# A change to a kernel

A Trainium2 kernel in raw Bass. Each change is traced through the code before it is run; then its result is given, and at the end why.

## The inputs

From the reference program:

~~~python
kernel_name = 'mk_recurrent_d1_jaxref_r4_c70a21'
~~~

The reference program's inputs, by name, type and shape:

~~~text
L0_attn_x: float32 [4, 1024, 256]
L0_attn_W_q: float32 [256, 256]
L0_attn_W_k: float32 [256, 256]
L0_attn_W_v: float32 [256, 256]
L0_attn_W_o: float32 [256, 256]
L0_ffn_wqkv: float32 [2, 256, 1536]
L0_ffn_q_scale: float32 [2, 64]
L0_ffn_k_scale: float32 [2, 64]
L0_ffn_wo: float32 [2, 512, 256]
L0_ffn_ln_g: float32 [2, 256]
L0_ffn_ln_b: float32 [2, 256]
L0_ffn_w1: float32 [2, 256, 1364]
L0_ffn_b1: float32 [2, 1364]
L0_ffn_w2: float32 [2, 682, 256]
L0_ffn_b2: float32 [2, 256]
~~~

## The kernel

This version passes the check below. Parts that the changes do not touch are left out, as marked.

~~~python
import numpy as np
import concourse.bass as bass
from concourse import mybir
from contextlib import ExitStack
F32 = mybir.dt.float32
F32R = mybir.dt.float32r
BF16 = mybir.dt.bfloat16
ALU = mybir.AluOpType
ACT = mybir.ActivationFunctionType
AX = mybir.AxisListType
P = 128
D = 256
KD = D // P
BATCH, SEQ = 4, 1024
TOK = BATCH * SEQ
TILES = TOK // P
TPB = SEQ // P
SUP = 4
SUPERS = TILES // SUP
ST_ROWS = BATCH * (SEQ + 1)
CH, CD = 16, 16
GH = 4
CG = CH // GH
# ... lines 24 to 30 left out
LAYERS = 2
# ... lines 32 to 35 left out
HC = 6
# ... lines 37 to 42 left out
ONE = 1
# ... lines 44 to 51 left out
def stack_transfers(K, QKP, VA, n, u):
    qs, ks, vin, _, _ = K.stacks
    parts = QKP[n].rearrange("(z h d) c s -> z c d h s", z=2, h=GH)
    out = []
    for r, (a, k) in enumerate(PAIRS):
# ... lines 57 to 64 stand in the diff
        mine = []
        def sem(name):
            mine.append(c.enter_context(nc.semaphore(name)))
            return mine[-1]
        wst, whi, wlo = (t[:, :, 0:768] for t in W.weights)
        xin = sb("p1_xin", [P, 2, SUP, D], F32)
        stt = sb("p1_stt", [P, 2, SUP, 6], F32)
        mv = sb("p1_mv", [P, 2, SUP, 2], F32)
        ve = sb("p1_ve", [P, 2, SUP], F32)
        rstd = sb("p1_rstd", [P, 2, SUP], F32)
        xn = sb("p1_xn", [P, 2, SUP, D], F32)
        thi = sb("p1_thi", [P, 2, KD, SUP * P], F32R)
        tlo = sb("p1_tlo", [P, 2, KD, SUP * P], F32R)
        parts = sb("p1_parts", [P, CG, 3, SUP * P], BF16)
        rest = sb("p1_rest", [P, CG, SUP * P], F32)
        vst = sb("p1_vst", [P, 2, CG, SUP, GH * CD], F32)
        pT = ps("p1_pT", [P, KD, 512], F32)
# ... lines 82 to 88 stand in the diff
        xn_stored, part_stored, v_stored = K.stored
        t_ready, t_hi, t_lo = sem("p1_t_ready"), sem("p1_t_hi"), sem("p1_t_lo")
        q_ready, part0, rest_ready, part1, part2 = (
            sem("p1_q_ready"), sem("p1_part0"), sem("p1_rest_ready"), sem("p1_part1"), sem("p1_part2"))
        v_ready, v_copied = sem("p1_v_ready"), sem("p1_v_copied")
        x_t = x.rearrange("(s n p) d -> s p n d", n=SUP, p=P)
        va_t = VA.rearrange("b g p (f n) c -> b f p g n c", f=2)
        block = c.enter_context(nc.Block())
        def steps(e, first, step):
            first()
            for s in range(SUPERS):
                step(s, s % 2, s // 2, s == SUPERS - 1)
        @block.sync
        def _(sp):
# ... lines 103 to 109 stand in the diff
            def store_xn(s, j, it):
                sp.wait_ge(xn_ready, ONE + s + 1)
                row = s * SUP * P + it + 1
                sp.dma_start(X[bass.ds(row, SUP * P), :].rearrange("(n p) d -> p n d", p=P),
                             xn[:, j]).then_inc(xn_stored[j], 16)
            def rest_of(s, j, it):
                for g in range(CG):
                    sp.wait_ge(part2, ONE + CG + s * CG + g + 1)
                    sp.dma_start(QKP[it * CG + g, :, :, j * 512:(j + 1) * 512],
                                 parts[:, g]).then_inc(part_stored[g], 16)
                    if g == 1 and s + 1 < SUPERS:
                        rows_of(s + 1, 1 - j)
                sp.wait_ge(v_copied, ONE + 2 + s * 2 + 2)
                sp.dma_start(va_t[it, j], vst[:, j]).then_inc(v_stored[j], 16)
            def first_group(turn):
                if turn == 0:
                    sp.wait_ge(part_stored[0], ONE + 2 * 16)
                    for i in range(2):
                        sp.wait_ge(v_stored[i], ONE + 16)
                share = -(-LOADS // FIRST_TURNS)
                for transfer in stack_transfers(K, QKP, VA, 0, 0)[turn * share:(turn + 1) * share]:
# ... lines 131 to 138 stand in the diff
                    first_group(s - FIRST_AT)
            steps(sp, lambda: rows_of(0, 0), step)
            for j in range(2):
                sp.wait_ge(xn_stored[j], ONE + 16 * SUPERS // 2)
            sp.wait_ge(K.zeroed, 32)
        @block.gpsimd
        def _(pool):
# ... lines 146 to 153 left out
            pool.sem_inc(part2, CG)
            def rstd_of(s, j):
                pool.wait_ge(mv_ready, ONE + (s + 1) * SUP)
                pool.sem_inc(K.passed, 1)
                pool.tensor_scalar(ve[:, j], mv[:, j, :, 1], 1e-5, None, ALU.add).then_inc(ve_ready, 1)
                pool.wait_ge(ve_ready, ONE + s + 1)
                pool.tensor_tensor(rstd[:, j], ve[:, j], K.mhalf[:, 0:SUP], ALU.pow).then_inc(rstd_ready, 1)
            def step(s, j, it, final):
                for g in range(CG):
                    pool.wait_ge(part1, ONE + s * CG + g + 1)
                    pool.tensor_tensor(parts[:, g, 2], rest[:, g], parts[:, g, 1],
# ... lines 165 to 170 stand in the diff
                pool.wait_ge(masked, ONE + 6)
                pool.affine_select(out=K.later[:, 512 - P:512], in_=K.later[:, 512 - P:512], compare_op=ALU.is_ge,
                                   fill=NEG, base=0, pattern=[[-1, P]], channel_multiplier=1).then_inc(masked, 1)
# ... lines 174 to 183 left out
                                       base=0, pattern=[[1, P]], channel_multiplier=-1).then_inc(masked, 1)
            def first():
                rstd_of(0, 0)
# ... lines 187 to 194 stand in the diff
            act.wait_ge(w_loaded, ONE + 32)
            act.activation(whi[:, :, :], wst[:, :, :], ACT.Copy).then_inc(w_hi, 1)
# ... lines 197 to 212 stand in the diff
            start_at_one(dve, mine + K.stacks[4] + K.stored + K.att_stored)
# ... lines 214 to 222 stand in the diff
                    dve.bn_aggr(mv[:, j, n], stt[:, j, n]).then_inc(mv_ready, 1)
            def normalise(s, j, it):
# ... lines 225 to 231 stand in the diff
                dve.wait_ge(t_hi, ONE + s + 1)
                dve.tensor_tensor(tlo[:, j], pT[:, :, :], thi[:, j].bitcast(F32), ALU.subtract).then_inc(t_lo, 1)
            def first():
                moments(0, 0, 0)
                normalise(0, 0, 0)
                dve.wait_ge(w_hi, ONE + 1)
                dve.tensor_tensor(wlo[:, :, :], wst[:, :, :], whi[:, :, :].bitcast(F32), ALU.subtract).then_inc(w_split, 1)
# ... lines 239 to 247 stand in the diff
                    dve.tensor_tensor(rest[:, g], pQ[:, g], parts[:, g, 0], ALU.subtract).then_inc(rest_ready, 1)
                    if g == CG - 2 and s + 2 < SUPERS:
# ... lines 250 to 261 stand in the diff
            def transposes(s, j):
                if s == 0:
                    pe.wait_ge(K.made, 6)
                pe.wait_ge(xn_ready, ONE + s + 1)
                pe.wait_ge(t_lo, ONE + s)
                for k in range(KD):
                    for n in range(SUP):
                        ins = pe.transpose(pT[:, k, n * P:(n + 1) * P], xn[:, j, n, k * P:(k + 1) * P], K.ident[:, :])
                ins.then_inc(t_ready, 1)
            def first():
                transposes(0, 0)
                pe.wait_ge(w_split, ONE + 1)
            def step(s, j, it, final):
                pe.wait_ge(t_lo, ONE + s + 1)
                for g in range(CG):
                    pe.wait_ge(rest_ready, ONE + s * CG + g + 1)
                    ws = slice(g * P, (g + 1) * P)
                    terms = [(w, t, k) for k in range(KD) for w, t in ((whi, thi), (whi, tlo), (wlo, thi))]
                    for i, (w, t, k) in enumerate(terms):
                        ins = pe.matmul(pQ[:, g], w[:, k, ws], t[:, j, k], start=i == 0, stop=i == len(terms) - 1)
                    ins.then_inc(q_ready, 1)
                    if g == CG - 2 and not final:
                        transposes(s + 1, 1 - j)
                for n in range(SUP):
                    v, o = n // 2, n % 2
                    if o == 0:
                        pe.wait_ge(v_copied, ONE + s * 2 + v + 1)
# ... lines 289 to 292 left out
                    if o == 1:
                        ins.then_inc(v_ready, 1)
            steps(pe, first, step)
def phase_causal(nc, K, W, X, QKP, VA, AO, wqkv):
    ITERS = BATCH * CG
    RING = 3
    MAXJOBS = [(h, i, ch) for i in range(TPB - 1, -1, -1) for h in range(GH) for ch in range(1 + i // 4)]
    NJ = len(MAXJOBS)
    PER = [6, 3, 6, 3, 6, 4, 5, 3, 3, 0, 0, 0]
    EARLY = {9: (0, 4), 10: (4, 6), 11: (6, 9)}
    PLACES = [(2, 3), (2, 6), (2, 3), (0, 1), (2, 4), (0, 3), (2, 3), (1, 7), (3, 8), (3, 3), (5, 5), (2, 6)]
    NEARLY = max(end for _, end in EARLY.values())
# ... lines 305 to 334 left out
        half, j = STEPS[k]
        q0 = max(half * HALF, j * P)
        return q0, (half + 1) * HALF - q0
    with ExitStack() as c:
        sb = lambda n, s, d: c.enter_context(nc.sbuf_tensor(n, s, d))
        ps = lambda n, s, d: c.enter_context(nc.psum_tensor(n, s, d))
        mine = []
        def sem(name):
            mine.append(c.enter_context(nc.semaphore(name)))
            return mine[-1]
# ... lines 345 to 358 left out
        ones = sem("ca_ones")
        shifted = [sem(f"ca_shifted{i}") for i in range(SLOTS)]
        ring_full, ring_free = sem("ca_ring_full"), sem("ca_ring_free")
        min_done, hi_done, split_done = sem("ca_min_done"), sem("ca_hi_done"), sem("ca_split_done")
        s_ready, p_ready, pv_done = sem("ca_s_ready"), sem("ca_p_ready"), sem("ca_pv_done")
# ... lines 364 to 369 stand in the diff
            first()
            for n in range(ITERS):
                step(n, n % SLOTS, n // SLOTS, n > 0, min(ITERS - 1 - n, 2))
        @block.gpsimd
        def _(pool):
# ... lines 375 to 380 left out
            def spread(u, it):
                pool.wait_ge(loaded[u % SLOTS], ONE + (it + 1 + u // SLOTS) * LOADS * 16)
                pool.sem_inc(K.passed, 1)
# ... lines 384 to 386 left out
            def step(n, u, it, started, more):
                for i, k in enumerate(DIAGONAL):
# ... lines 389 to 392 left out
                    for pair in range(2):
                        p = pr[:, k % 2, pair, :, 0:P]
                        pool.wait_ge(p_ready, ONE + 2 + n * 2 * NSTEP + 2 * k + pair + 1)
                        pool.sem_inc(K.passed, 1)
# ... lines 397 to 400 left out
        def _(sp):
            def load(n, u):
                xn_stored, part_stored, v_stored = K.stored
                sp.wait_ge(part_stored[n % CG], ONE + (n // CG + 1) * 2 * 16)
                for i in range(2):
                    sp.wait_ge(v_stored[i], ONE + (n // CG + 1) * 16)
                for transfer in stack_transfers(K, QKP, VA, n, u):
                    sp.dma_start(*transfer).then_inc(loaded[u], 16)
            def place_shift(u, jobs):
                sp.wait_ge(ring_free, ONE + RING + jobs)
                for part in range(2):
                    sp.dma_start(qs[SHIFT_ROW + part:SHIFT_ROW + part + 1, u, :, :],
                                 shift[part * GH:(part + 1) * GH, :]).then_inc(shifted[u], 16)
            def store(n, half, jobs):
                sp.wait_ge(ring_free, ONE + RING + jobs)
                sp.dma_start(ao_t[n // CG, half, n % CG], att[:, half].rearrange("p t h d -> p t (h d)"))\
                  .then_inc(att_stored[half], 16)
            def first():
                for n in range(1, SLOTS):
# ... lines 420 to 426 stand in the diff
                    sp.wait_ge(s_ready, ONE + n * 2 * NSTEP)
                    load(n - 1 + SLOTS, (u - 1) % SLOTS)
                for job, kind, half in sum(at, []):
                    if kind == "out":
                        store(n - half, half, n * RJ + job + 1)
                    elif kind == "shift":
                        place_shift((u + 1) % SLOTS, n * RJ + job + 1)
            run(sp, first, step)
            store(ITERS - 1, 1, (ITERS - 1) * RJ + NJ + 3)
        @block.tensor
        def _(pe):
            def ring(job, n):
                pe.wait_ge(ring_free, ONE + n * RJ + job + 1)
                return pR[job % RING]
            def maxima(idx, n, u, job):
                h, i, ch = MAXJOBS[idx]
                k0 = ch * 512
                w = min((i + 1) * P - k0, 512)
                bank = ring(*job)
                pe.matmul(bank[:, 0:w], qs[0:SHIFT_ROW, u, h, i * P:(i + 1) * P],
                          ks[0:SHIFT_ROW, u, h, k0:k0 + w], start=True, stop=True).then_inc(ring_full, 1)
            def load_wait(u, it):
                pe.wait_ge(loaded[u % SLOTS], ONE + (it + 1 + u // SLOTS) * LOADS * 16)
            def turn_shift(n, job):
                pe.wait_ge(split_done, ONE + n + 1)
                view = ring(*job)[0:2 * GH, :].bitcast(BF16)
                for i in range(TPB):
                    ins = pe.transpose(view[:, i * P:(i + 1) * P], nms[:, i].rearrange("p a h -> p (a h)"),
                                       K.identb[:, :])
                ins.then_inc(ring_full, 1)
# ... lines 457 to 482 left out
            def turn_out(n, half, job):
# ... lines 484 to 487 left out
                ins.then_inc(ring_full, 1)
            def first():
# ... lines 490 to 499 stand in the diff
                    for job, kind, which in jobs:
                        if kind == "max":
                            maxima(which, n + 1, (u + 1) % SLOTS, (job, n))
                        elif kind == "early":
                            if which == 0:
                                load_wait(u + 2, it)
                            maxima(which, n + 2, (u + 2) % SLOTS, (job, n))
                        elif kind == "shift":
                            turn_shift(n + 1, (job, n))
# ... lines 509 to 513 left out
                for k in range(NSTEP):
# ... lines 515 to 521 left out
                    elif started:
# ... lines 523 to 526 left out
            turn_out(ITERS - 1, 1, (NJ + 2, ITERS - 1))
        @block.scalar
        def _(act):
# ... lines 530 to 540 left out
                        copy_out(n, 0)
                        if 0 <= n - SPLIT_AT < 3:
                            qkv_high(act, W, 0, n - SPLIT_AT)
# ... lines 544 to 555 stand in the diff
                jb, n = job
                dve.wait_ge(ring_full, ONE + n * RJ + jb + 1)
                if ch * 512 + w == (i + 1) * P:
                    dve.sem_inc(K.passed, 1)
                    dve.tensor_tensor_reduce(masked[:, jb % RING, 0:w], pR[jb % RING][:, 0:w], later[:, 512 - w:512],
                                             -1.0, BIG, ALU.add, ALU.min, mx[:, i, h, ch:ch + 1])\
                       .then_inc(ring_free, 1)
                else:
                    dve.tensor_reduce(mx[:, i, h, ch:ch + 1], pR[jb % RING][:, 0:w], AX.X, ALU.max,
                                      negate=True).then_inc(ring_free, 1)
            def split(n, jobs_before):
                dve.wait_ge(ring_free, ONE + RING + jobs_before)
                dve.tensor_tensor(nm[:, :, :], mx[:, :, :, 0], mx[:, :, :, 1], ALU.min).then_inc(min_done, 1)
                dve.wait_ge(min_done, ONE + n + 1)
                dve.tensor_copy(nms[:, :, 0], nm[:, :, :]).then_inc(hi_done, 1)
                dve.wait_ge(hi_done, ONE + n + 1)
                dve.tensor_tensor(nms[:, :, 1], nm[:, :, :], nms[:, :, 0], ALU.subtract).then_inc(split_done, 1)
            def take_shift(job):
                jb, m = job
                dve.wait_ge(ring_full, ONE + m * RJ + jb + 1)
                dve.tensor_copy(shift[:, :], pR[jb % RING][0:2 * GH, :].bitcast(BF16)).then_inc(ring_free, 1)
            def take_out(n, half, job):
                jb, m = job
                dve.wait_ge(ring_full, ONE + m * RJ + jb + 1)
                v = pR[jb % RING][:, :].rearrange("p (t h c) -> p t h c", t=SUP, h=GH)
                dve.reciprocal(rec[:, half], v[:, :, :, CD]).then_inc(rec_done, 1)
                dve.wait_ge(rec_done, ONE + n * 2 + half + 1)
                dve.wait_ge(att_stored[half], ONE + n * 16)
                dve.tensor_tensor(att[:, half], v[:, :, :, 0:CD],
                                  rec[:, half, :, :, None].broadcast_to([P, SUP, GH, CD]),
                                  ALU.mult).then_inc(ring_free, 1)
            def first():
# ... lines 588 to 596 stand in the diff
                    if kind == "early":
                        take_max(which, (job, n))
                    elif kind == "max":
                        take_max(which, (job, n))
                        if which == NJ - 1:
                            split(n + 1, n * RJ + job + 1)
                    elif kind == "shift":
                        dve.wait_ge(shifted[u], ONE + (it + 1) * 2 * 16)
                        take_shift((job, n))
                    else:
                        take_out(n - which, which, (job, n))
            dve.sem_inc(ring_free, RING)
            run(dve, first, step)
            take_out(ITERS - 1, 1, (NJ + 2, ITERS - 1))
def load_row(sp, W, layer, X, w, j):
    r0 = stage_row(2 * layer, w)
    sp.dma_start(W.xt[:, j], X[bass.ds(r0, P), :]).then_inc(W.sems["x_loaded"][j], 16)
    sp.dma_start(W.hs[:, j], X[bass.ds(r0 - 1, P), P:D]).then_inc(W.sems["x_loaded"][j], 16)
def load_rows(sp, W, layer, X):
    for w in range(4):
        load_row(sp, W, layer, X, w, w)
# ... lines 618 to 622 left out
def qkv_high(act, W, layer, z):
    st, hi, _ = (t[:, :, z * INNER:(z + 1) * INNER] for t in W.weights)
    act.wait_ge(W.sems["qkv_loaded"][z], ONE + (layer + 1) * 16)
    act.activation(hi, st, ACT.Copy).then_inc(W.sems["w_hi"], 1)
def split_qkv(e, W, layer, z):
    st, hi, lo = (t[:, :, z * INNER:(z + 1) * INNER] for t in W.weights)
    e.wait_ge(W.sems["w_hi"], ONE + 4 * layer + z + 1)
    e.tensor_tensor(lo, st, hi.bitcast(F32), ALU.subtract).then_inc(W.sems["w_split"], 1)
# ... lines 631 to 638 left out
    half = slice(3 * P * part, (3, WHOLE)[part] * P)
# ... lines 640 to 642 left out
def phase_window(nc, K, W, F, layer, X, wqkv, wo, qk_scales, w1, ln_g, ln_b, b1):
# ... lines 644 to 648 left out
    S = W.sems
    g0 = layer * NW
# ... lines 651 to 657 left out
    def blocks(j):
# ... lines 659 to 668 left out
    with nc.Block() as block:
        @block.sync
        def _(sp):
            def load(w, j, it):
                load_row(sp, W, layer, X, w, j % 4)
            if layer:
                for i in range(2):
                    sp.wait_ge(F.sems["x2_stored"][i], ONE + layer * (SUPERS // 2) * 16)
# ... lines 677 to 688 left out
            def start_feed():
                HA = WHOLE * P
                sp.wait_ge(S["w_split"], ONE + 4 * layer + 4)
                sp.sem_inc(K.passed, 1)
                sp.wait_ge(F.sems["cleared"], ONE + 2 * layer + 1)
                sp.sem_inc(K.passed, 1)
# ... lines 695 to 703 left out
                sp.sem_inc(K.passed, 1)
# ... lines 705 to 864 left out
        def _(dve):
            def split(i, lo, st, hi):
                dve.wait_ge(S["w_hi"], ONE + 4 * layer + i + 1)
                dve.tensor_tensor(lo, st, hi.bitcast(F32), ALU.subtract).then_inc(S["w_split"], 1)
            def lo_of(w, j, it):
                dve.wait_ge(S["t_hi"], ONE + g0 + w + 1)
                dve.tensor_tensor(tlo[:, j % 2], pX[:, 3, 0:D].rearrange("p (k t) -> p k t", k=KD),
                                  thi[:, j % 2].bitcast(F32), ALU.subtract).then_inc(S["t_lo"], 1)
# ... lines 873 to 891 left out
            def maxima(w, j, it, hf):
                dve.wait_ge(S["s_ready"], ONE + 2 * (g0 + w) + hf + 1)
                dve.sem_inc(K.passed, 1)
                keys = len(blocks(j)) * P
                for n in range(4 * hf, 4 * hf + 4):
                    ins = dve.tensor_tensor_reduce(sm[:, n, 0:keys], pS[:, n // 2, n % 2, 0:keys], masks[:, j % 2, 0:keys],
                                                   -1.0, BIG, ALU.add, ALU.min, nmax[:, n:n + 1])
                ins.then_inc(S["max_ready"], 1)
            def normalise(w, j, it, hf):
                dve.wait_ge(S["exp_done"], ONE + 2 + 2 * (g0 + w) + hf + 1)
                dve.reciprocal(rsum[:, 4 * hf:4 * hf + 4], sums[:, 4 * hf:4 * hf + 4]).then_inc(S["rsum_ready"], 1)
                dve.wait_ge(S["rsum_ready"], ONE + 2 * (g0 + w) + hf + 1)
                keys = len(blocks(j)) * P
                for h in range(4 * hf, 4 * hf + 4):
                    ins = dve.tensor_scalar(pn[:, h, 0:keys], pe_[:, h, 0:keys], rsum[:, h:h + 1], None, ALU.mult)
                ins.then_inc(S["pn_ready"], 1)
# ... lines 908 to 1130 left out
def phase_feed(nc, K, W, F, layer, X, wqkv, w2, b2, AO, x, woc, out):
# ... lines 1132 to 1135 left out
     ahi, alo, xb, x2, pT, pH, pO) = F.tensors
    w1_st, w1_hi, w1_lo = W.weights
    S = F.sems
    g0 = layer * NS
# ... lines 1140 to 1160 left out
    with nc.Block() as block:
        @block.sync
        def _(sp):
# ... lines 1164 to 1173 left out
            def load_x(s, j):
                sp.dma_start(xr[:, j], X[bass.ds(row(2 * layer + 1, s), N), :].rearrange("(n p) d -> p n d", p=P))\
                  .then_inc(S["x_loaded"][j], 16)
# ... lines 1177 to 1208 left out
            if closing:
                sp.wait_ge(S["w_split"], ONE + 4 * layer + 4)
                sp.dma_start(wo_st, woc.rearrange("(k p) n -> p k n", p=P)).then_inc(O.wo_loaded, 16)
                for i in range(2):
                    sp.wait_ge(K.att_stored[i], ONE + BATCH * CG * 16)
# ... lines 1214 to 1240 left out
        def _(pool):
            pool.memset(w2_st[:, HC - 1], 0.0).then_inc(S["cleared"], 1)
            def rstd_of(s, j):
                pool.wait_ge(S["mv_ready"], ONE + (g0 + s + 1) * SUP)
                pool.sem_inc(K.passed, 1)
                pool.tensor_scalar(ve[:, j], mv[:, j, :, 1], 1e-5, None, ALU.add).then_inc(S["ve_ready"], 1)
                pool.wait_ge(S["ve_ready"], ONE + g0 + s + 1)
                pool.tensor_tensor(rstd[:, j], ve[:, j], K.mhalf[:, 0:SUP], ALU.pow).then_inc(S["rstd_ready"], 1)
            def add_b2(s, j, it):
                pool.wait_ge(S["x_loaded"][j], ONE + (layer * (NS // 2) + it + 1) * 16)
# ... lines 1251 to 1284 left out
        def _(act):
            def turned(s, j):
# ... lines 1287 to 1292 left out
                act.activation(thi[j][:, :, :], hf[:, :, :], ACT.Copy).then_inc(S["t_hi"], 1)
            def gelus(s, j, midway=lambda: None):
                for ch in range(HC):
                    if ch == HC // 2:
                        midway()
                    u = (g0 + s) * HC + ch
                    act.wait_ge(S["g_ready"], ONE + u + 1)
                    act.wait_ge(S["act_ready"], ONE + u + 1)
                    rows = slice(0, P) if ch < WHOLE else slice(GATE_ROW, GATE_ROW + TAIL)
                    act.activation(gl[rows, ch % 2], pH[rows, ch % 2, 1], ACT.Gelu, bias=b1g[rows, ch:ch + 1])\
# ... lines 1303 to 1308 stand in the diff
                act.wait_ge(O.turned, ONE + s + 1)
                for k in range(KD):
                    ins = act.activation(a_hi(s)[k], pT[:, k], ACT.Copy)
                ins.then_inc(O.hi, 1)
            def silus(s):
                act.wait_ge(S["x2_ready"], ONE + 2 + SUP * (g0 + s + 1))
                act.wait_ge(O.prod_ready, ONE + s * 2)
# ... lines 1316 to 1323 stand in the diff
                if within(s, 0) is not None:
                    gelus(s, j)
                if s == 1:
                    turned(s + 1, 1 - j)
                if not closing and s == L:
                    act.wait_ge(S["g_ready"], ONE + (g0 + NS) * HC)
                    for z in range(3):
                        qkv_high(act, W, layer + 1, z)
                if closing and s == 1:
                    act.wait_ge(O.wo_loaded, ONE + 16)
                    act.activation(O.wo_hi[:, :, :], wo_st, ACT.Copy).then_inc(O.wo_split, 1)
# ... lines 1335 to 1343 left out
            if closing:
                for n in range(SUP):
                    act.wait_ge(S["x2_ready"], ONE + 2 + SUP * (g0 + L) + n + 1)
                    act.activation(by_tile(gate[1], n), x2[:, L % 2, n], ACT.Silu).then_inc(O.gate_ready, 1)
        @block.vector
        def _(dve):
            def stats(s, j, it, half):
                dve.wait_ge(S["h_loaded"][j], ONE + (layer * (NS // 2) + it + 1) * 32)
                for n in range(2 * half, 2 * half + 2):
                    dve.bn_stats(stt[:, j, n], hh[:, j, n]).then_inc(S["stats"], 1)
            def means(s, j):
                dve.wait_ge(S["stats"], ONE + (g0 + s) * SUP + SUP)
                dve.sem_inc(K.passed, 1)
                for n in range(SUP):
                    dve.bn_aggr(mv[:, j, n], stt[:, j, n]).then_inc(S["mv_ready"], 1)
            def normalise(s, j, half):
                dve.wait_ge(S["rstd_ready"], ONE + g0 + s + 1)
                for n in range(2 * half, 2 * half + 2):
                    ins = dve.tensor_scalar(hn[j][:, n], hh[:, j, n], mv[:, j, n, 0:1], rstd[:, j, n:n + 1],
                                            ALU.subtract, ALU.mult)
                if half:
                    ins.then_inc(S["hn_ready"], 1)
            def lo_of(s, j):
                dve.wait_ge(S["t_hi"], ONE + g0 + s + 1)
                dve.tensor_tensor(tlo[j][:, :, :], hf[:, :, :], thi[j][:, :, :].bitcast(F32), ALU.subtract).then_inc(S["t_lo"], 1)
# ... lines 1369 to 1381 left out
            def tail_low(s, j):
                u = (g0 + s) * HC + WHOLE
                rows = slice(GATE_ROW, GATE_ROW + TAIL)
                dve.wait_ge(S["a_hi"], ONE + u + 1)
                dve.tensor_tensor(ahi[rows, j, WHOLE], af[rows, WHOLE % 2], ahi[rows, j, WHOLE].bitcast(F32),
                                  ALU.subtract).then_inc(S["tail_lo"], 1)
# ... lines 1388 to 1410 left out
            def residual(s, j, it):
                dve.wait_ge(S["xb_ready"], ONE + g0 + s + 1)
                if closing:
                    dve.wait_ge(O.gate_ready, ONE + max(s - 1, 0))
# ... lines 1415 to 1420 stand in the diff
                        tail_low(s + 1, 1 - j)
                    if not closing and s == L - 1 and n:
                        split_qkv(dve, W, layer + 1, n - 1)
# ... lines 1424 to 1432 left out
                    dve.tensor_tensor(x2[:, j, n], pO[:, n % 2, 0:D], xb[:, j, n], ALU.add).then_inc(S["x2_ready"], 1)
                if closing and s == L:
                    closing_tile(2)
# ... lines 1436 to 1451 stand in the diff
                stats(1, 1, 0, half)
            means(1, 1)
            for half in range(2):
# ... lines 1455 to 1476 stand in the diff
                       .then_inc(O.wo_split, 1)
                if closing and s == NS:
# ... lines 1479 to 1482 left out
        def _(pe):
# ... lines 1484 to 1492 left out
            def up(s, j, midway=lambda: None):
                pe.wait_ge(S["t_lo"], ONE + g0 + s + 1)
                for ch in range(HC):
                    if ch == HC // 2:
                        midway()
                    u = (g0 + s) * HC + ch
# ... lines 1499 to 1516 left out
            def attend(s):
                pe.wait_ge(O.lo_ready, ONE + s + 1)
                if s == L - 1:
                    pe.wait_ge(S["act_ready"], ONE + 2 + (g0 + NS) * HC)
# ... lines 1521 to 1529 left out
            def down(s, j):
                for n in range(SUP):
# ... lines 1532 to 1540 left out
                    pe.wait_ge(S["tail_lo"], ONE + g0 + s + 1)
# ... lines 1542 to 1549 left out
            pe.wait_ge(S["w_split"], ONE + 4 * layer + 1)
            def midway():
                pe.wait_ge(S["w_split"], ONE + 4 * layer + 3)
                turn(1, 1)
            up(0, 0, midway)
            def step(s, j, it):
                if s > 1 and within(s, 1) is not None:
                    turn(s + 1, 1 - j)
                if within(s, 0) is not None:
                    up(s, j, lambda: turn_a(s - 2) if closing and s >= 2 else None)
                    if s == 1:
                        turn(s + 1, 1 - j)
                        pe.wait_ge(S["w_split"], ONE + 4 * layer + 4)
# ... lines 1563 to 1570 left out
def start_at_one(e, sems):
    for s in sems:
        for x in (s if isinstance(s, list) else [s]):
            e.sem_inc(x, ONE)
# ... lines 1575 to 1579 left out
    W.tensors = (
        sb("wo_st", [P, KI, D], F32), sb("wo_hi", [P, KI, D], F32R), sb("wo_lo", [P, KI, D], F32R),
        sb("scales", [P, 4, LD], F32), sb("tab", [P, TPB, 4, LD], F32),
        W.xt, W.hs,
        sb("thi", [P, 2, KD, P], F32R), sb("tlo", [P, 2, KD, P], F32R),
        sb("qk", [P, 2, 2 * INNER], F32), sb("sq", [P, 2 * INNER], F32),
# ... lines 1586 to 1596 left out
    F.b1a, F.b1g = sb("b1a", [P, HC], F32), sb("b1g", [P, HC], F32)
    F.lng, F.lnb = sb("lng", [P, KD], F32), sb("lnb", [P, KD], F32)
    F.stt, F.mv = sb("stt", [P, 2, SUP, 6], F32), sb("mv", [P, 2, SUP, 2], F32)
    F.ve, F.rstd = sb("ve", [P, 2, SUP], F32), sb("rstd", [P, 2, SUP], F32)
    F.hn, F.hf = sb("hn0", [P, SUP, D], F32), sb("hf", [P, KD, N], F32)
    F.thi, F.tlo = sb("thi0", [P, KD, N], F32R), sb("tlo0", [P, KD, N], F32R)
# ... lines 1603 to 1606 left out
    F.tensors = (
        sb("w2_st", [P, HC, D], F32), sb("w2_hi", [P, HC, D], F32R), sb("w2_lo", [P, HC, D], F32R),
        F.b1a, F.b1g, F.lng, F.lnb,
        sb("b2t", [P, D], F32), F.hh, sb("xr", [P, 2, SUP, D], F32),
        F.stt, F.mv, F.ve, F.rstd, [F.hn, sb("hn1", [P, SUP, D], F32)], F.hf,
        [F.thi, sb("thi1", [P, KD, N], F32R)], [F.tlo, sb("tlo1", [P, KD, N], F32R)], sb("gl", [P, 2, N], F32),
# ... lines 1613 to 1619 left out
def program(nc, x, wqk, wv, woc, wqkv, wo, qk_scales, ln_g, ln_b, w1, b1, w2, b2, tables, out):
    with ExitStack() as c:
        sb = lambda n, s, d: c.enter_context(nc.sbuf_tensor(n, s, d))
        X = nc.dram_tensor("X", [(2 * LAYERS + 1) * ST_ROWS, D], F32, kind="Internal").ap()
        QKP = nc.dram_tensor("QKP", [BATCH * CG, P, 3, SEQ], BF16, kind="Internal").ap()
        VA = nc.dram_tensor("VA", [BATCH, CG, P, TPB, GH * CD], F32, kind="Internal").ap()
        AO = nc.dram_tensor("AO", [TOK, D], F32, kind="Internal").ap()
        K = Named()
        K.passed = c.enter_context(nc.semaphore("passed"))
        K.ident = sb("ident", [P, P], F32)
        K.identb = sb("identb", [P, P], BF16)
        K.mhalf = sb("mhalf", [P, 2 * LH], F32)
        K.zeros = sb("zeros", [(2 * LAYERS + 1) * BATCH, D], F32)
        K.masks = sb("masks", [P, 2, 2 * P], F32)
        K.base = sb("base", [P, TPB, 4, LD], F32)
# ... lines 1635 to 1651 left out
        K.starts = [(x, ONE) for sems in (WS, FS) for v in sems.values() for x in (v if isinstance(v, list) else [v])]
# ... lines 1653 to 1655 left out
        K.made = c.enter_context(nc.semaphore("made"))
        K.zeroed = c.enter_context(nc.semaphore("zeroed"))
        K.tables = tables
        W, F = Named(), Named()
        W.weights = (sb("big_st", [P, KD, 2 * HC * P], F32), sb("big_hi", [P, KD, 2 * HC * P], F32R),
                     sb("big_lo", [P, KD, 2 * HC * P], F32R))
        W.sems, F.sems, F.closing = WS, FS, OS
        W.xt, W.hs, W.x1 = sb("w_xt", [P, 4, D], F32), sb("w_hs", [P, 4, P], F32), sb("w_x1", [P, 2, D], F32)
        F.hh, F.x2 = sb("f_hh", [P, 2, SUP, D], F32), sb("f_x2", [P, 2, SUP, D], F32)
        K.att = sb("ca_att", [P, 2, SUP, GH, CD], F32)
        K.att_stored = [c.enter_context(nc.semaphore(f"ca_att_stored{i}")) for i in range(2)]
        with ExitStack() as c1:
            K.stacks = (c1.enter_context(nc.sbuf_tensor("ca_qs", [SROWS, SLOTS, GH, SEQ], BF16)),
                        c1.enter_context(nc.sbuf_tensor("ca_ks", [SROWS, SLOTS, GH, SEQ], BF16)),
                        c1.enter_context(nc.sbuf_tensor("ca_vin", [P, SLOTS, TPB, GH * CD], F32)),
                        c1.enter_context(nc.sbuf_tensor("ca_va", [P, SLOTS, TPB, GH * VW], F32)),
                        [c1.enter_context(nc.semaphore(f"ca_loaded{i}")) for i in range(SLOTS)])
            K.later = c1.enter_context(nc.sbuf_tensor("ca_later", [P, 512], F32))
# ... lines 1674 to 1680 stand in the diff
            with ExitStack() as cl:
                shared_tensors(nc, cl, F)
                with ExitStack() as cw:
                    window_tensors(nc, cw, W)
                    phase_window(nc, K, W, F, layer, X, wqkv, wo, qk_scales, w1, ln_g, ln_b, b1)
                with ExitStack() as cf:
                    feed_tensors(nc, cf, F)
                    phase_feed(nc, K, W, F, layer, X, wqkv, w2, b2, AO, x, woc, out)
def rotary_tables():
    f = np.float32
    half = np.arange(0, LD, 2, dtype=f)
# ... lines 1692 to 1724 left out
~~~

## The check

Each version is built for the chip and then run in the instruction-level simulator with its race detector on. The run must end, and the outputs must be finite and agree with the reference within bounds. A version can fail by a data race, a semaphore race, a deadlock, NaN or inf, wrong values, a read of memory that it has not written, or a refusal by the build. The simulator fills memory that was never written with NaN and refuses most reads of bytes that still belong to an earlier tile.

## Change 1, to the kernel above

~~~diff
--- before.py
+++ after.py
@@ -57,8 +57,9 @@
         rows = slice(r * CD, (r + 1) * CD)
         out += [(qs[rows, u], parts[0, a]), (ks[rows, u], parts[1, k])]
     return out + [(vin[:, u], VA[n // CG, n % CG])]
-def phase_project(nc, K, W, x, X, QKP, VA, wqk, wv):
+def phase_project(nc, K, W, F, x, X, QKP, VA, wqk, wv):
     FIRST_AT, FIRST_TURNS = 2, 4
+    AHEAD = 6
     with ExitStack() as c:
         sb = lambda n, s, d: c.enter_context(nc.sbuf_tensor(n, s, d))
         ps = lambda n, s, d: c.enter_context(nc.psum_tensor(n, s, d))
@@ -82,7 +83,8 @@
         pQ = ps("p1_pQ", [P, 4, 512], F32)
         pV = ps("p1_pV", [P, 2, 2, D], F32)
         w_loaded, w_hi, w_split, masked = sem("p1_w_loaded"), sem("p1_w_hi"), sem("p1_w_split"), sem("p1_masked")
-        x_loaded = [sem(f"p1_x_loaded{i}") for i in range(2)]
+        x_loaded = [sem(f"p1_x_loaded{i}") for i in range(AHEAD)]
+        blocks = [xin[:, 0], xin[:, 1], F.hh[:, 0], F.hh[:, 1], F.x2[:, 0], F.x2[:, 1]]
         stats = sem("p1_stats")
         mv_ready, ve_ready, rstd_ready = sem("p1_mv_ready"), sem("p1_ve_ready"), sem("p1_rstd_ready")
         xn_ready = sem("p1_xn_ready")
@@ -103,7 +105,8 @@
             sp.dma_start(xin[:, 0], x_t[0]).then_inc(x_loaded[0], 16)
             sp.dma_start(wst[:, :, 0:512], wqk.rearrange("(k p) n -> p k n", p=P)).then_inc(w_loaded, 16)
             sp.dma_start(wst[:, :, 512:768], wv.rearrange("(k p) n -> p k n", p=P)).then_inc(w_loaded, 16)
-            sp.dma_start(xin[:, 1], x_t[1]).then_inc(x_loaded[1], 16)
+            for i in range(1, AHEAD):
+                sp.dma_start(blocks[i], x_t[i]).then_inc(x_loaded[i], 16)
             sp.dma_start(K.base[:, :, :, :], K.tables).then_inc(K.zeroed, 16)
             sp.wait_ge(K.made, 1)
             sp.dma_start(X.rearrange("(g r) d -> g r d", r=SEQ + 1)[:, 0, :], K.zeros[:, :]).then_inc(K.zeroed, 16)
@@ -131,8 +134,8 @@
                     sp.dma_start(*transfer).then_inc(K.stacks[4][0], 16)
             def rows_of(s, j):
                 store_xn(s, j, s // 2)
-                if s + 2 < SUPERS:
-                    sp.dma_start(xin[:, j], x_t[s + 2]).then_inc(x_loaded[j], 16)
+                if s + AHEAD < SUPERS:
+                    sp.dma_start(blocks[s], x_t[s + AHEAD]).then_inc(x_loaded[s], 16)
             def step(s, j, it, final):
                 rest_of(s, j, it)
                 if FIRST_AT <= s < FIRST_AT + FIRST_TURNS:
@@ -165,6 +168,8 @@
                                        ALU.subtract).then_inc(part2, 1)
                     if g == CG - 2 and s + 2 < SUPERS:
                         rstd_of(s + 2, j)
+                for t, n in K.starts[s::SUPERS]:
+                    pool.sem_inc(t, n)
             def causal_presets():
                 pool.memset(K.mx[:, :, :, :], BIG)
                 pool.memset(K.later[:, :], 0.0).then_inc(masked, 1)
@@ -187,8 +192,6 @@
                 rstd_of(1, 1)
                 window_masks()
                 causal_presets()
-                for t, n in K.starts:
-                    pool.sem_inc(t, n)
             steps(pool, first, step)
         @block.scalar
         def _(act):
@@ -197,16 +200,27 @@
             def hi_of(s, j):
                 act.wait_ge(t_ready, ONE + s + 1)
                 act.activation(thi[:, j], pT[:, :, :], ACT.Copy).then_inc(t_hi, 1)
+            def high(s, g):
+                act.wait_ge(q_ready, ONE + s * CG + g + 1)
+                act.wait_ge(part_stored[g], ONE + s * 16)
+                act.activation(parts[:, g, 0], pQ[:, g], ACT.Copy).then_inc(part0, 1)
+            def middle(s, g):
+                act.wait_ge(rest_ready, ONE + CG + s * CG + g + 1)
+                act.activation(parts[:, g, 1], rest[:, g], ACT.Copy).then_inc(part1, 1)
             def step(s, j, it, final):
                 for g in range(CG):
-                    u = s * CG + g
-                    act.wait_ge(q_ready, ONE + u + 1)
-                    act.wait_ge(part_stored[g], ONE + s * 16)
-                    act.activation(parts[:, g, 0], pQ[:, g], ACT.Copy).then_inc(part0, 1)
-                    act.wait_ge(rest_ready, ONE + CG + u + 1)
-                    act.activation(parts[:, g, 1], rest[:, g], ACT.Copy).then_inc(part1, 1)
+                    high(s, g)
+                    if g:
+                        middle(s, g - 1)
                     if g == CG - 2 and not final:
                         hi_of(s + 1, 1 - j)
+                middle(s, CG - 1)
+                for v in range(2):
+                    act.wait_ge(v_ready, ONE + s * 2 + v + 1)
+                    if v == 0:
+                        act.wait_ge(v_stored[j], ONE + it * 16)
+                    act.activation(vst[:, j, :, 2 * v:2 * v + 2],
+                                   pV[:, v].rearrange("p n (g c) -> p g n c", g=CG), ACT.Copy).then_inc(v_copied, 1)
             steps(act, lambda: hi_of(0, 0), step)
         @block.vector
         def _(dve):
@@ -214,9 +228,9 @@
             dve.sem_inc(rest_ready, CG)
             dve.sem_inc(v_copied, 2)
             def moments(s, j, it):
-                dve.wait_ge(x_loaded[j], ONE + (it + 1) * 16)
+                dve.wait_ge(x_loaded[s % AHEAD], ONE + (s // AHEAD + 1) * 16)
                 for n in range(SUP):
-                    dve.bn_stats(stt[:, j, n], xin[:, j, n]).then_inc(stats, 1)
+                    dve.bn_stats(stt[:, j, n], blocks[s % AHEAD][:, n]).then_inc(stats, 1)
                 dve.wait_ge(stats, ONE + s * SUP + SUP)
                 dve.sem_inc(K.passed, 1)
                 for n in range(SUP):
@@ -225,7 +239,7 @@
                 dve.wait_ge(xn_stored[j], ONE + it * 16)
                 dve.wait_ge(rstd_ready, ONE + s + 1)
                 for n in range(SUP):
-                    ins = dve.tensor_scalar(xn[:, j, n], xin[:, j, n], mv[:, j, n, 0:1], rstd[:, j, n:n + 1],
+                    ins = dve.tensor_scalar(xn[:, j, n], blocks[s % AHEAD][:, n], mv[:, j, n, 0:1], rstd[:, j, n:n + 1],
                                             ALU.subtract, ALU.mult)
                 ins.then_inc(xn_ready, 1)
             def lo_of(s, j):
@@ -239,9 +253,9 @@
                 lo_of(0, 0)
                 moments(1, 1, 0)
             def step(s, j, it, final):
+                if not final:
+                    normalise(s + 1, 1 - j, it + j)
                 for g in range(CG):
-                    if g == 1 and not final:
-                        normalise(s + 1, 1 - j, it + j)
                     u = s * CG + g
                     dve.wait_ge(part0, ONE + u + 1)
                     dve.wait_ge(part2, ONE + u + 1)
@@ -250,12 +264,6 @@
                         moments(s + 2, j, it + 1)
                     if g == CG - 2 and not final:
                         lo_of(s + 1, 1 - j)
-                for v in range(2):
-                    dve.wait_ge(v_ready, ONE + s * 2 + v + 1)
-                    if v == 0:
-                        dve.wait_ge(v_stored[j], ONE + it * 16)
-                    dve.tensor_copy(vst[:, j, :, 2 * v:2 * v + 2],
-                                    pV[:, v].rearrange("p n (g c) -> p g n c", g=CG)).then_inc(v_copied, 1)
             steps(dve, first, step)
         @block.tensor
         def _(pe):
@@ -364,6 +372,7 @@
         cut, va_preset, va_ready = sem("ca_cut"), sem("ca_va_preset"), sem("ca_va_ready")
         ot_copied, rec_done = sem("ca_ot_copied"), sem("ca_rec_done")
         att_stored = K.att_stored
+        by_dve = [ring_full, ring_free, min_done, hi_done, split_done, rec_done]
         ao_t = AO.rearrange("(b f t p) (g c) -> b f g p t c", b=BATCH, f=2, p=P, g=CG)
         block = c.enter_context(nc.Block())
         def run(e, first, step):
@@ -420,7 +429,7 @@
                     load(n, n)
                 load_rows(sp, W, 0, X)
                 load_qkv(sp, W, 0, wqkv)
-                place_shift(0, NJ + NEARLY + 1)
+                place_shift(0, NJ + 1)
             def step(n, u, it, started, more):
                 at, _ = plan(started, more)
                 if n and n - 1 + SLOTS < ITERS:
@@ -490,10 +499,10 @@
                 pe.wait_ge(loaded[0], ONE + LOADS * 16)
                 for idx in range(NJ):
                     maxima(idx, 0, 0, (idx, 0))
+                turn_shift(0, (NJ, 0))
                 load_wait(1, 0)
                 for idx in range(NEARLY):
-                    maxima(idx, 1, 1, (NJ + idx, 0))
-                turn_shift(0, (NJ + NEARLY, 0))
+                    maxima(idx, 1, 1, (NJ + 1 + idx, 0))
             def step(n, u, it, started, more):
                 at, _ = plan(started, more)
                 def do(jobs):
@@ -544,12 +553,13 @@
             def copy_out(n, half):
                 act.wait_ge(pv_done, ONE + n * NSTEP + (TPB // 2, NSTEP)[half])
                 act.activation(ot[:, half], pO[:, :], ACT.Copy).then_inc(ot_copied, 1)
+            start_at_one(act, [t for t in mine if t not in by_dve])
             act.sem_inc(p_ready, 2)
             run(act, lambda: None, step)
             copy_out(ITERS - 1, 1)
         @block.vector
         def _(dve):
-            start_at_one(dve, mine)
+            start_at_one(dve, by_dve)
             def take_max(idx, job):
                 h, i, ch = MAXJOBS[idx]
                 w = min((i + 1) * P - ch * 512, 512)
@@ -588,9 +598,9 @@
                 for idx in range(NJ):
                     take_max(idx, (idx, 0))
                 split(0, NJ)
+                take_shift((NJ, 0))
                 for idx in range(NEARLY):
-                    take_max(idx, (NJ + idx, 0))
-                take_shift((NJ + NEARLY, 0))
+                    take_max(idx, (NJ + 1 + idx, 0))
             def step(n, u, it, started, more):
                 at, _ = plan(started, more)
                 for job, kind, which in sum(at, []):
@@ -1303,6 +1313,9 @@
                        .then_inc(S["gelu_done"], 1)
                     act.wait_ge(S["act_ready"], ONE + 2 + u + 1)
                     act.activation(ahi[:, j, ch], af[:, ch % 2], ACT.Copy).then_inc(S["a_hi"], 1)
+                    if s == 0 and ch == 0:
+                        act.wait_ge(S["w_loaded"], ONE + (layer + 1) * 4 * 16)
+                        act.activation(w2_hi[:, :, :], w2_st[:, :, :], ACT.Copy).then_inc(S["w_hi"], 1)
                     if closing and ch == HC // 2 and s >= 2:
                         attended(s - 2)
             def attended(s):
@@ -1316,8 +1329,6 @@
                 act.activation(gate[0], x2[:, s % 2].rearrange("p (k n) d -> p k (n d)", k=KD), ACT.Silu)\
                    .then_inc(O.gate_ready, 1)
             gelus(0, 0, lambda: turned(1, 1))
-            act.wait_ge(S["w_loaded"], ONE + (layer + 1) * 4 * 16)
-            act.activation(w2_hi[:, :, :], w2_st[:, :, :], ACT.Copy).then_inc(S["w_hi"], 1)
             def step(s, j, it):
                 if s > 1 and within(s, 1) is not None:
                     turned(s + 1, 1 - j)
@@ -1415,6 +1426,8 @@
                 else:
                     dve.wait_ge(S["x2_stored"][j], ONE + (layer * (NS // 2) + it) * 16)
                 for n in range(SUP):
+                    if s == 0 and n == 2:
+                        lo_of(2, 0)
                     if n >= 2 and within(s, 3) is not None:
                         normalise(s + 3, 1 - j, n - 2)
                     if n == SUP - 1 and within(s, 1) is not None:
@@ -1436,16 +1449,19 @@
                     closing_tile(3)
             def body(s, j, it):
                 for ch in range(HC):
+                    if s == 1 and ch == 1:
+                        dve.wait_ge(S["tail_lo"], ONE + g0 + 1)
                     gated(s, j, ch)
                     if within(s, 2) is not None:
                         if ch < 2:
                             stats(s + 2, j, it + 1, ch)
                         elif ch == 2:
                             means(s + 2, j)
-                    if s == 1 and ch == 2:
-                        dve.wait_ge(S["w_hi"], ONE + 4 * layer + 4)
-                        dve.tensor_tensor(w2_lo[:, :, :], w2_st[:, :, :], w2_hi[:, :, :].bitcast(F32), ALU.subtract)\
-                           .then_inc(S["w_split"], 1)
+                    if s == 1 and ch == 0:
+                        tail_low(0, 0)
+                    elif s == 1 and ch == 1:
+                        for half in range(2):
+                            normalise(2, 0, half)
                     if closing and ch == WHOLE - 1 and s >= 2:
                         attended_lo(s - 2)
             for half in range(2):
@@ -1455,22 +1471,21 @@
                 normalise(1, 1, half)
             for ch in range(HC):
                 gated(0, 0, ch)
-                if ch == HC // 2:
+                if ch == 2:
+                    dve.wait_ge(S["w_hi"], ONE + 4 * layer + 4)
+                    dve.tensor_tensor(w2_lo[:, :, :], w2_st[:, :, :], w2_hi[:, :, :].bitcast(F32), ALU.subtract)\
+                       .then_inc(S["w_split"], 1)
+                elif ch == HC // 2:
                     lo_of(1, 1)
                 elif ch == WHOLE - 1:
                     for half in range(2):
                         stats(2, 0, 1, half)
                     means(2, 0)
-            tail_low(0, 0)
-            for half in range(2):
-                normalise(2, 0, half)
             def step(s, j, it):
                 if s > 1 and within(s, 1) is not None:
                     lo_of(s + 1, 1 - j)
                 if within(s, 0) is not None:
                     body(s, j, it)
-                if s == 1:
-                    lo_of(s + 1, 1 - j)
                 if closing and s == 1:
                     dve.wait_ge(O.wo_split, ONE + 1)
                     dve.tensor_tensor(O.wo_lo[:, :, :], wo_st, O.wo_hi[:, :, :].bitcast(F32), ALU.subtract)\
@@ -1674,7 +1689,7 @@
             K.mx = c1.enter_context(nc.sbuf_tensor("ca_mx", [P, TPB, GH, 2], F32))
             K.stored = [[c1.enter_context(nc.semaphore(f"p1_{n}{i}")) for i in range(k)]
                         for n, k in (("xn_stored", 2), ("part_stored", CG), ("v_stored", 2))]
-            phase_project(nc, K, W, x, X, QKP, VA, wqk, wv)
+            phase_project(nc, K, W, F, x, X, QKP, VA, wqk, wv)
             phase_causal(nc, K, W, X, QKP, VA, AO, wqkv)
         for layer in range(LAYERS):
             W.name, F.name = ("w_", "wb_")[layer], ("f_", "fb_")[layer]
~~~

### Trace

1. Hunks in order.
- `phase_project` takes `F`, and `AHEAD = 6`.
- Six `x_loaded` semaphores, and `blocks` over `xin`, `F.hh`, `F.x2`.
- SP issues six loads up front. `rows_of` reloads only while `s + 6 < 8`.
- Pool spreads `K.starts` over its steps.
- ACT is split into `high`/`middle`, with `middle` one group late, and takes the two `pV` copies and `v_copied`.
- DVE reads `blocks`, normalises before the groups, and drops the V copies.
- Causal: `turn_shift(0)`, `take_shift` and `place_shift(0)` move to job NJ. The ONE increments are split between ACT and DVE.
- Feed: the `w2_hi` copy moves into `gelus` at s=0, ch=0, and the `w2_lo` split to ch 2 of the prologue. `lo_of(2,0)` moves into `residual(0)`, `tail_low(0,0)` and `normalise(2,0)` into `body(1)`.
- The call passes `F`.

2. Input blocks. TILES=32, SUPERS=8. Loads 0..5 fill blocks 0..5, each [P,SUP,D] fp32. `rows_of(0)` loads x_t[6] into blocks[0], `rows_of(1)` loads x_t[7] into blocks[1]. Could a reload overwrite data still in use? `store_xn` first does `sp.wait_ge(xn_ready, ONE + s + 1)`, attached to the last normalise of s, which follows its statistics. `moments(6)` waits x_loaded[0] ≥ ONE+32, `moments(5)` waits x_loaded[5] ≥ ONE+16. The second increment of x_loaded[0] follows the first through xn_ready. `F.hh` and `F.x2` are allocated before `c1`, so they exist at the call. Closed.

3. Earlier normalise. At step s it needs xn_stored[1-j] ≥ ONE+(it+j)*16.
- s=0: ONE+0. s=1: ONE+16 on slot 0, from `rows_of(0)` in the prologue. s=2: ONE+16 on slot 1, from `rows_of(1)`, issued in `rest_of(0)` at g=1. s=6: slot 1, ONE+48, stores 1, 3, 5, the last issued in `rest_of(4)`.
- rstd_ready for s+1 comes from Pool step s-1 at g=2, after part1(s-1,2). ACT gives that after `high(s-1,3)`, so PE must pass `transposes(s)`. That needs xn_ready s+1, given at the start of DVE step s-1, and t_lo of s-1. There is no cycle.
- Old xn[1-j] was read by transposes(s-1), and DVE has already waited on t_hi for it.

4. ACT reorder. With CG=4 it runs high0, high1, middle0, high2, middle1, hi_of, high3, middle2, middle3. Does `middle` lose the part_stored guard? It always follows `high(s,g)`, which waits `part_stored[g]` ≥ ONE+s*16. The rest of group g cannot be overwritten by s+1, because DVE waits part2. PE rewrites pQ[g] only after rest_ready of the previous super, and that follows part0. High(s,0) needs the store of (s-1,0): middle(s-1,0) and Pool precede it, and SP passes its earlier v_copied waits because ACT ended those supers. Closed.

5. V copies. `pV[:, v]` is [P,2,256], 2 KiB, one bank. ACT may read PSUM and writes SBUF. PE waits v_copied ≥ ONE+2s+v+1 before reusing the bank. At s=0, v=0 that is 2, reached only after DVE's ONE and its +2 (value 3). ACT's first increment follows v_ready and so follows PE's wait, which removes a semaphore race. SP waits ONE+2+2s+2 before the store, and ACT waits v_stored[j] ≥ ONE+16*it before rewriting vst. Did DVE's removed v_ready wait protect `tlo`? lo_of(s+2) waits t_hi, which follows t_ready from PE after the V matmuls of s; the Trainium skill says matmuls complete in program order. Closed.

6. `K.starts[s::SUPERS]` for s=0..7 partitions the list, so each entry is incremented once. The printed entries belong to the window and feed semaphores; the lines after them are left out.

7. Causal order. NJ=48, NEARLY=9. PE gives jobs 0..47 to maxima, 48 to the shift, 49..57 to early maxima. DVE consumes the same numbers in the same order, and the total stays 58. `turn_shift` waits split_done ≥ ONE+1, and split(0,48) needs only ring_free ≥ ONE+3+48, from take_max. `place_shift(0, 49)` waits ONE+3+49, exactly after take_shift. Early maxima of n=1 write `mx` after split's min_done wait. Closed.

8. Starts. Could the list test miss a handle? `sem` returns `mine[-1]`, the same object. ring_full, ring_free, min_done, hi_done, split_done and rec_done are started by DVE before it adds RING. The rest start on ACT, p_ready before its +2. `shifted[0]` needs ONE+32 and the next DMA on that slot comes only in later steps. Lines 530 to 540 are left out.

9. Feed, w2. ACT in gelus(0), ch 0, waits for all four weight loads, then writes w2_hi. DVE waits w_hi ≥ ONE+4*layer+4 after gated(0,2). ACT has act_ready for ch 0 from gated(0,0), so it passes. The loads themselves are in left-out SP lines. PE waits w_split +4 after up(1), met earlier now. A question is the wait `ONE + 4 * layer + 3` at PE's ch 3: the w2 increment now follows only gated(0,2), hence PE's ch 2, so it is no longer behind that wait. If the second or third w1 split ran on another engine inside this block, the wait could be met by the wrong increment. The DVE prologue as printed has none, but Pool lines 1251 to 1284 and the window lines are left out. Neither a fault nor a full closure follows.

10. tail_low(0,0). gated(1,1,0) writes af slot 0; tail_low reads slot 1 (ch 5, if WHOLE=5 as the tail is the last chunk) after a_hi of it. `dve.wait_ge(S["tail_lo"], ONE + g0 + 1)` stands before gated(1,1,1) rewrites slot 1. PE's down(0) waits tail_lo but comes after up(1), whose chunks need only act_ready. No cycle.

11. normalise(2,0) at ch 1 of body(1). rstd_ready ≥ ONE+g0+3 comes from means(2,0) at ch 4 of the prologue. stats(3) and means(3) touch slot 1, so mv[:,0] and hh[:,0] stand. turn(2,0) on PE comes after up(1), so hn_ready may arrive this late.

12. lo_of(2,0) in residual(0) at n=2. The call of residual is left out; by the dependence on down(0) it belongs to step 1. t_hi needs turned(2), which ACT does after gelus(1). down(0) needs x2_ready only of n-2, given at n=0 and 1. up(2) needs t_lo +3 and comes after down(0). Can turned(3) overwrite `hf` first? turn(3) needs hn_ready of normalise(3), whose last half is at n=3 of residual(0), after lo_of(2,0) on the in-order DVE. Closed.

13. Weighing. The printed lines give no certain fault. The riskiest new accesses are the early w2 increment of w_split, open on left-out lines, and af slot 1, closed by the new tail_lo wait. The block reload is closed by xn_ready. The forecast is a pass, with a semaphore race the main alternative.

Verdict before the run: it passes the check (chance of passing: 71 in 100).

### Result

The version passed the check.

## Why change 1 passed

A near version failed with a data race:

~~~text
RaceCondition: Single-core race (core 0)
WRITE(f_af) without proper synchronization with prior op READ(f_af) which is DVE instruction #2654, but this WRITE is only synchronized with DVE instructions through #2651.
Prior Instruction I-17906 : DVE TensorTensor wait:S[f_a_hi]>=7 out=[dt.float32r@f_ahi_set+395776:[[6144, 42], [1, 512]]] in=[dt.float32@f_af_set+66048:[[1024, 42], [1, 512]], dt.float32@f_ahi_set+395776:[[6144, 42], [1, 512]]] op=AluOpType.subtract  update:S[f_tail_lo]++1
[cut]
~~~

From that version to this one:

~~~diff
--- before.py
+++ after.py
@@ -1450,4 +1450,6 @@
             def body(s, j, it):
                 for ch in range(HC):
+                    if s == 1 and ch == 1:
+                        dve.wait_ge(S["tail_lo"], ONE + g0 + 1)
                     gated(s, j, ch)
                     if within(s, 2) is not None:
~~~

The weak place is `af` slot 1 in the feed. `tail_low(0, 0)` now runs after `gated(1, 1, 0)` and reads `af[rows, WHOLE % 2]`. The message's `wait:S[f_a_hi]>=7` equals ONE+0+WHOLE+1, so WHOLE is 5 and the slot is 1. The next `gated`, at ch 1, reuses that slot.

The guard is `dve.wait_ge(S["tail_lo"], ONE + g0 + 1)`, placed under `if s == 1 and ch == 1` before `gated(s, j, ch)`. It is met only by the increment attached to tail_low's subtraction, so the read has finished.

The near version lacks only those two lines. Its message names the subtraction, I-17906, as the prior READ(f_af), DVE instruction #2654, while the WRITE is synchronized with DVE only through #2651. The writing instruction is not named; it is likely the write in `gated(1, 1, 1)`, whose body is left out. The rule comes from the message: a later write must be ordered after the completion of a DVE read, and program position alone did not satisfy the checker.

Before the change `tail_low(0, 0)` stood after the whole prologue and before `normalise(2, 0, half)` and `body(1)`. The exact wait that covered it then is in left-out lines.

On a chip. No chip run of this version is shown, and a pass in the simulator leaves that open.

The trace in hindsight. The forecast was right. Step 10 decided it: it names the slot and the `tail_lo` wait that the near version lacks.

Recounted: 48+1+9 = 58 ring jobs; `moments(6)` waits ONE+32; normalise at s=6 waits ONE+48 on slot 1; `a_hi` value 7 confirms step 10's WHOLE=5.

The pass settles, for the checker, step 9's doubt on `w_split` at ONE+4*layer+3, and step 8's on lines in the left-out causal scalar block. Step 12's placing of residual(0) and step 10's claim on `down(0)` following `up(1)` rested partly on left-out lines; step 6 did not see the later `K.starts` additions.

To carry over. When a read of a double-buffered slot is moved past work into the next iteration, find the next write of that slot and check that a wait or an explicit drain ahead of it proves the moved read complete, as the wait on `tail_lo` does here, even when the read is on the same in-order DVE queue.
